# A change to a kernel

A Trainium2 kernel in raw Bass. Each change is traced through the code before it is run; then its result is given, and at the end why.

## The inputs

From the reference program:

~~~python
kernel_name = 'mk_decoder_preln_d4_seqx_r8_040d6f'
~~~

The reference program's inputs, by name, type and shape:

~~~text
x: float32 [8, 128, 128]
ctx_1024: float32 [8, 128, 128]
mask_BxS2_bf1: bool [8, 128]
L0_attn_ln_w: float32 [128]
L0_attn_ln_b: float32 [128]
L0_attn_W_in: float32 [128, 512]
L0_attn_conv_w: float32 [256, 1, 4]
L0_attn_conv_b: float32 [256]
L0_attn_W_xproj: float32 [256, 136]
L0_attn_W_dt: float32 [8, 256]
L0_attn_b_dt: float32 [256]
L0_attn_A_log: float32 [256, 64]
L0_attn_D: float32 [256]
L0_attn_W_out: float32 [256, 128]
L0_xattn_W_q: float32 [128, 128]
L0_xattn_W_kv: float32 [128, 256]
L0_xattn_W_c: float32 [128, 128]
L0_ffn_gate_weight: float32 [8, 128]
L0_ffn_w_gate: float32 [8, 64, 128]
L0_ffn_w_up: float32 [8, 64, 128]
L0_ffn_w_down: float32 [8, 128, 64]
L0_ffn_ws_gate: float32 [128, 128]
L0_ffn_ws_up: float32 [128, 128]
L0_ffn_ws_down: float32 [128, 128]
L1_attn_qkv_w: float32 [384, 128]
L1_attn_qkv_b: float32 [384]
L1_attn_proj_w: float32 [128, 128]
L1_attn_proj_b: float32 [128]
L1_attn_rel_pos_emb: float32 [255, 128]
L1_xattn_W: float32 [128, 256]
L1_xattn_b: float32 [128]
L1_ffn_Wg: float32 [128, 16]
L1_ffn_bg: float32 [16]
L1_ffn_bias: float32 [16]
L1_ffn_W1: float32 [16, 128, 256]
L1_ffn_b1: float32 [16, 256]
L1_ffn_W2: float32 [16, 256, 128]
L1_ffn_b2: float32 [16, 128]
L2_attn_wq: float32 [128, 128]
L2_attn_wk: float32 [128, 32]
L2_attn_wv: float32 [128, 32]
L2_attn_wo: float32 [128, 128]
L2_xattn_w_sim: float32 [384]
L2_xattn_b_sim: float32 [1]
L2_xattn_W_qv: float32 [512, 128]
L2_xattn_b_qv: float32 [128]
L2_ffn_ln1_w: float32 [128]
L2_ffn_ln1_b: float32 [128]
L2_ffn_ln2_w: float32 [128]
L2_ffn_ln2_b: float32 [128]
L2_ffn_Wqkv: float32 [128, 384]
L2_ffn_bqkv: float32 [384]
L2_ffn_Wo: float32 [128, 128]
L2_ffn_bo: float32 [128]
L2_ffn_gate_W: float32 [128, 8]
L2_ffn_fc1_w: float32 [8, 512, 128]
L2_ffn_fc1_b: float32 [8, 512]
L2_ffn_fc2_w: float32 [8, 128, 512]
L2_ffn_fc2_b: float32 [8, 128]
L3_attn_W_attn: float32 [128, 256]
L3_attn_b_attn: float32 [256]
L3_attn_W_k2: float32 [128, 128]
L3_attn_b_k2: float32 [128]
L3_attn_W_proj: float32 [128, 128]
L3_attn_b_proj: float32 [128]
L3_xattn_Wq: float32 [128, 128]
L3_xattn_bq: float32 [128]
L3_xattn_Wk: float32 [128, 128]
L3_xattn_bk: float32 [128]
L3_xattn_Wv: float32 [128, 128]
L3_xattn_bv: float32 [128]
L3_xattn_Wo: float32 [128, 128]
L3_xattn_bo: float32 [128]
L3_ffn_shared_up: float32 [512, 128]
L3_ffn_shared_gate: float32 [512, 128]
L3_ffn_shared_down: float32 [128, 512]
L3_ffn_routed_up: float32 [7, 512, 128]
L3_ffn_routed_gate: float32 [7, 512, 128]
L3_ffn_routed_down: float32 [7, 128, 512]
L3_ffn_router_w: float32 [7, 128]
~~~

## The kernel

This version passes the check below. Parts that the changes do not touch are left out, as marked.

~~~python
from contextlib import ExitStack
import numpy as np
import concourse.bass as bass
from concourse import mybir
F32 = mybir.dt.float32
BF16 = mybir.dt.bfloat16
U8 = mybir.dt.uint8
U32 = mybir.dt.uint32
I32 = mybir.dt.int32
ACT = mybir.ActivationFunctionType
ALU = mybir.AluOpType
AX = mybir.AxisListType
B, S, D = 8, 128, 128
# ... lines 14 to 29 left out
        self.sem, self.n, self.i, self.k = sem, 0, None, 0
# ... lines 31 to 47 left out
        self.sem, self.n, self.base = sem, 0, 0
# ... lines 49 to 51 left out
    def at(self, n):
        return self.base + n
class Ring:
    def __init__(self, sem, depth, spare=0):
        self.sem, self.depth, self.spare = sem, depth, spare
# ... lines 57 to 62 left out
    table, at = {}, 0
# ... lines 64 to 93 left out
class Model:
    def __init__(self, nc, ctx, dram):
# ... lines 96 to 132 left out
        self.normed, self.turned = sem("normed"), sem("turned")
# ... lines 134 to 151 left out
        self.sb, self.sem = sb, sem
# ... lines 153 to 167 left out
        at, n = ROWS_AT[name]
# ... lines 169 to 214 left out
class Norm:
# ... lines 216 to 224 left out
    def emit(self, block, complete=None):
# ... lines 226 to 228 left out
        def copy_turned(engine, half):
# ... lines 230 to 235 left out
            elif weight is None:
# ... lines 237 to 240 left out
        def _(dve):
# ... lines 242 to 258 left out
            dve.wait_ge(m.turned, 2 * n + 1)
# ... lines 260 to 267 left out
        def _(pe):
            pe.wait_ge(m.stats_ready, 2 * n + 1)
            keep_awake(nc, m, ps[:, HALF:], 8)
            for b in range(B):
                pe.wait_ge(m.normed, n * B + b + 1)
                t = nc.tensor.transpose(ps[:, b * S:(b + 1) * S], dst[:, b, :], m.w("ident"))
                if b % 4 == 3:
                    t.then_inc(m.turned, 1)
# ... lines 276 to 278 left out
        def _(act):
            act.wait_ge(m.turned, 2 * n + 2)
# ... lines 281 to 331 left out
        self.bank = {(0, 0): PT[0], (1, 0): PT[1], (0, 1): PO, (1, 1): back, (2, 0): scores[2], (2, 1): scores[3]}
# ... lines 333 to 339 left out
    def at(self, j, half):
        return self.order.index((j, half)) + 1
# ... lines 342 to 377 left out
        self.nc.scalar.activation(self.out(j, half), self.flat(self.bank[j, half]), ACT.Identity, bias=self.parts[j][3]
                                  ).then_inc(self.ready.sem, self.ready.by(1))
# ... lines 380 to 392 left out
        self.nc.vector.tensor_copy(m.V[:, :, :, 0:DH], m.XN[:].rearrange("p b (h d) -> p b h d", h=H)
                                   ).then_inc(self.values_ready.sem, self.values_ready.by(2))
    def set_spare(self):
        m = self.m
        for at, value in ((slice(DH, DH + 1), 1.0), (slice(DH + 1, None), 0.0)):
            self.nc.gpsimd.memset(m.V[:, :, :, at], value).then_inc(self.spare_set.sem, self.spare_set.by(1))
    def wait_ready(self, engine, j, half):
        if self.turn and (j, half) == (0, 0):
            engine.wait_ge(self.queries_added.sem, self.queries_added.at(1))
        else:
            engine.wait_ge(self.ready.sem, self.ready.at(self.ready_order.index((j, half)) + 1))
    def wait_values(self, pe, half):
        pe.wait_ge(self.values_ready.sem, self.values_ready.at(half + 1))
        if self.fresh and half == 0:
            pe.wait_ge(self.spare_set.sem, self.spare_set.at(2))
class Output:
    def __init__(self, nc, m, weight, bias_row=None, bias_times=1.0, target=None, norm=None):
        self.nc, self.m, self.weight, self.bias_row, self.bias_times = nc, m, weight, bias_row, bias_times
        self.Y = m.X if target is None else target
        self.norm = norm or (m.X, m.XN)
    def enter(self, call, ctx, sb, scores, PT):
        m = self.m
        self.OT = sb("OT", [D, T])
        self.turned_bank, self.sum_bank = scores[0:2], scores[2:4]
        self.turned, self.copied, self.projected = m.tally("o_turned"), m.tally("o_copied"), m.tally("o_projected")
        self.stage = Norm(self.nc, m, ctx, *self.norm, ps=PT[:].rearrange("p k j s -> p (k j s)"))
    def turn(self, b):
        t = self.nc.tensor.transpose(self.turned_bank[b // 4][:, b % 4, :], self.m.O[:, b, :], self.m.w("ident"))
        if b in (3, 6, 7):
            t.then_inc(self.turned.sem, self.turned.by(1))
    def copy(self, act, k):
        first, last = ((0, 4), (4, 7), (7, 8))[k]
        act.wait_ge(self.turned.sem, self.turned.at(k + 1))
        in_ = self.turned_bank[first // 4][:, first % 4:first % 4 + last - first, :]
        out = self.OT[:, first * S:last * S].rearrange("p (b s) -> p b s", s=S)
        self.nc.scalar.activation(out, in_, ACT.Copy).then_inc(self.copied.sem, self.copied.by(1))
    def project(self, b):
        t = self.nc.tensor.matmul(self.sum_bank[b // 4][:, b % 4, :], self.OT[:, b * S:(b + 1) * S], self.weight,
                                  start=True, stop=True)
        if b % 4 == 3:
            t.then_inc(self.projected.sem, self.projected.by(1))
    def wait_copied(self, pe, k):
        pe.wait_ge(self.copied.sem, self.copied.at(k + 1))
    def add_bias(self):
        self.m.dve_steps.inc(self.nc.vector.scalar_tensor_tensor(
            out=self.Y[:], in0=bcast_mid(self.bias_row, B), scalar=self.bias_times, in1=self.Y[:], op0=ALU.mult,
            op1=ALU.add))
    def add(self, dve, half):
        dve.wait_ge(self.projected.sem, self.projected.at(half + 1))
        if half == 0:
            dve.wait_ge(self.m.dve_steps.sem, self.m.dve_steps.n)
        bs = slice(4 * half, 4 * half + 4)
        return self.m.dve_steps.sem, self.m.dve_steps.inc(
            self.nc.vector.tensor_tensor(self.Y[:, bs, :], self.Y[:, bs, :], self.sum_bank[half], ALU.add))
def attend(nc, m, QT, KT, O, bias, beside=None, inputs=None, output=None, mixed=None):
    call = m.n_attn
    m.n_attn += 1
    U0, B0 = call * B * NG, call * B
    UNITS = B * NG
    with ExitStack() as ctx:
        sb = lambda name, shape, dt=F32: ctx.enter_context(nc.sbuf_tensor(f"{name}_a{call}", shape, dt))
        ps = lambda name, shape: ctx.enter_context(nc.psum_tensor(f"{name}{call}", shape, F32))
        KH = [sb(f"KH{i}", [D, HG, S]) for i in range(2)]
        shifted = [sb(f"shifted{i}", [S, HG, S]) for i in range(4)]
        PTs = [sb(f"PTs{i}", [S, HG, S]) for i in range(4)]
        POs = [sb(f"POs{i}", [128, NG, S]) for i in range(2)]
        nmax, rsum = sb("nmax", [S, 4, HG]), sb("rsum", [S, 2, H])
        score_banks = [ps(f"scores{i}_", [S, HG, S]) for i in range(4)]
        scores = [bank[:] for bank in score_banks]
        PTw = ps("PT", [S, 2, HG, S])
        PT = [PTw[:, i, :, :] for i in range(2)]
        PO_bank, back_bank = ps("PO", [128, NG, S]), ps("back", [S, NG, 128])
        PO, back = PO_bank[:], back_bank[:]
        if inputs is not None:
            inputs.enter(call, sb, scores, PT, PO, back)
        if output is not None:
            output.enter(call, ctx, sb, scores, PTw)
        block = ctx.enter_context(nc.Block())
        ident = m.w("ident")
        turned = inputs is not None and inputs.turn
# ... lines 473 to 480 stand in the diff
                    inputs.wait_ready(pool, 1, b // 4)
                nc.gpsimd.tensor_tensor(KH[b % 2][:], bcast_mid(KT[:, b * S:(b + 1) * S], HG),
                                        bcast_last(m.w("head_mask"), S), ALU.mult).then_inc(m.kh_ready, 1)
            if turned:
                inputs.add(pool, 1, 0)
            mask_keys(0)
            if inputs is not None and inputs.fresh:
                inputs.set_spare()
# ... lines 489 to 496 stand in the diff
            def add_bias(u):
                if u >= 4:
                    pe.wait_ge(m.exped, U0 + u - 3)
                elif u >= 2 and inputs is not None:
                    if inputs.v_source is not None:
                        pe.wait_ge(inputs.values_ready.sem, inputs.values_ready.at(u - 1))
                    else:
                        inputs.wait_ready(pe, 2, u - 2)
                for k, (w, x) in enumerate(bias(u % NG, u // NG)):
                    nc.tensor.matmul(scores[u % 4], w, x, start=(k == 0), stop=False)
            def score(u):
                g, b = u % NG, u // NG
                rows = slice(32 * g, 32 * g + 32)
                if g == 0:
                    pe.wait_ge(m.kh_ready, B0 + b + 1)
                    if inputs is not None and b % 4 == 0:
                        inputs.wait_ready(pe, 0, b // 4)
                nc.tensor.matmul(scores[u % 4], QT[rows, b * S:(b + 1) * S], KH[b % 2][rows, :, :], start=False,
                                 stop=True).then_inc(m.scored, 1)
            def turn(u):
                pe.wait_ge(m.exped, U0 + u + 1)
                if u >= 2:
                    pe.wait_ge(m.pt_copied, U0 + u - 1)
                elif turned:
                    pe.wait_ge(inputs.taken.sem, inputs.taken.at(inputs.at(0, 1)))
                for j in range(HG):
                    t = nc.tensor.transpose(PT[u % 2][:, j, :], shifted[u % 4][:, j, :], ident)
                t.then_inc(m.p_turned, 1)
            def weigh(u):
                g, b = u % NG, u // NG
                pe.wait_ge(m.pt_copied, U0 + u + 1)
                if g == 0 and b >= 1:
                    pe.wait_ge(m.po_copied, B0 + b)
                if g == 0 and inputs is not None:
                    if b == 0 and turned:
                        pe.wait_ge(inputs.taken.sem, inputs.taken.at(inputs.at(1, 1)))
                    elif b == 0:
                        inputs.wait_ready(pe, 0, 1)
                    if b % 4 == 0:
                        inputs.wait_values(pe, b // 4)
                for j in range(HG):
                    t = nc.tensor.matmul(PO[32 * j:32 * j + 32, g, :], m.V[:, b, g * HG + j, :], PTs[u % 4][:, j, :],
                                         start=True, stop=True)
                t.then_inc(m.weighed, 1)
            def turn_back(b):
                pe.wait_ge(m.po_copied, B0 + b + 1)
                if b >= 1:
                    pe.wait_ge(m.out_done, B0 + b)
                elif inputs is not None and not turned:
                    inputs.wait_ready(pe, 1, 1)
                for g in range(NG):
                    t = nc.tensor.transpose(back[:, g, :], POs[b % 2][:, g, :], ident)
                t.then_inc(m.turned_back, 1)
            if inputs is not None:
                for j, half in inputs.early:
                    inputs.product(pe, j, half)
                if inputs.v_source is not None:
                    for half in range(2):
                        inputs.values(half)
            for u in (0, 1):
                add_bias(u)
            if turned:
                inputs.product(pe, 0, 1)
            for u in (0, 1):
                score(u)
            for u in (2, 3):
                add_bias(u)
            for u in (2, 3):
                score(u)
            if inputs is not None and not turned:
                inputs.product(pe, 0, 1)
            for u in range(0, UNITS, 2):
                turn(u)
                turn(u + 1)
                if u + 4 < UNITS:
                    add_bias(u + 4)
                    add_bias(u + 5)
                if u == 0 and inputs is not None:
                    inputs.product(pe, 1, 1)
                if u % NG == 2 and u >= NG:
# ... lines 577 to 606 left out
        def _(dve):
# ... lines 608 to 631 left out
            if turned:
# ... lines 633 to 636 left out
            elif inputs is not None and inputs.v_bias is not None:
# ... lines 638 to 641 left out
            for u in range(0, UNITS, 2):
                copy(u)
                copy(u + 1)
                if u == 0 and turned:
# ... lines 646 to 655 left out
        def _(act):
# ... lines 657 to 670 left out
            if inputs is not None and not turned:
# ... lines 672 to 676 left out
            for u in range(0, UNITS, 2):
                exp(u)
                exp(u + 1)
                if u in (0, 2) and inputs is not None and not turned:
# ... lines 681 to 698 left out
        py = ctx.enter_context(nc.psum_tensor(f"tail_y{n}", [S, B, D], F32))
# ... lines 700 to 735 left out
        py = ctx.enter_context(nc.psum_tensor(f"sum_y{m.n_proj}", [S, B, D], F32))
# ... lines 737 to 958 left out
def scan_block(nc, m, u, gate, delta, du, A_pairs, D_order, B2, C2, Cz, du_stored, spread):
# ... lines 960 to 962 left out
    with ExitStack() as ctx:
# ... lines 964 to 971 left out
        py = decay[2][:].rearrange("p s i t -> p (s i) t")
# ... lines 973 to 984 left out
        table_summed, table_turned, table_copied, table_stored = (
            m.sem(f"table_{n}") for n in ("summed", "turned", "copied", "stored"))
        gated, widened, loaded_first = m.sem("mamba_gated"), m.sem("mask_widened"), m.sem("loaded_first")
# ... lines 988 to 1029 left out
        def _(pe):
# ... lines 1031 to 1088 left out
            for p in range(TILES // 2 + 5):
# ... lines 1090 to 1098 left out
                if p == TILES // 2 + 3:
                    pe.wait_ge(gated, 2)
# ... lines 1101 to 1103 left out
                if p == TILES // 2 + 4:
                    pe.wait_ge(gated, 4)
# ... lines 1106 to 1118 left out
            pe.wait_ge(gated, 5)
# ... lines 1120 to 1163 left out
        def gate_at(dve, c, first, end):
            at = slice(first * S, end * S)
            dve.wait_ge(y_copied, IC * (end - 1) + c + 1)
            nc.vector.tensor_tensor(du[:, c, at], du[:, c, at], gate[:, c, at], ALU.mult).then_inc(gated, 1)
# ... lines 1168 to 1199 left out
class Route:
# ... lines 1201 to 1211 left out
    def emit(self, block):
# ... lines 1213 to 1217 left out
        def _(dve):
# ... lines 1219 to 1224 left out
            elif kind == "softmax_all":
# ... lines 1226 to 1282 left out
        def _(act):
# ... lines 1284 to 1286 left out
            elif kind == "softmax_all":
# ... lines 1288 to 1293 left out
def sparse_stage(nc, m, layer, routed, FC, kind, func, weights, source, rows=(), b2=None, gated=False, last=False,
# ... lines 1295 to 1300 left out
    F = FC * 128
    down = 2 * F if gated else F
    WIDTH = down + F + (0 if gated else FC)
    UPS, HIDS, LAG = (2, 3, 1) if gated else (3, 4, 2)
    TURNS = 2 if gated else 1
    XTS = 3
    BESIDE = 2 * FC if gated else 0
# ... lines 1308 to 1310 left out
    with ExitStack() as ctx:
        sb = lambda name, shape, dt=F32: ctx.enter_context(nc.sbuf_tensor(f"{name}_s{call}", shape, dt))
        bank = lambda name: ctx.enter_context(nc.psum_tensor(f"{name}_s{call}", [128, HALF], F32))
        sem = lambda name: m.tally(name)
# ... lines 1315 to 1323 left out
        hid = [sb(f"hid{i}", [128, FC, 128]) for i in range(HIDS)]
# ... lines 1325 to 1327 left out
        G = [bank(f"G{i}") for i in range(UPS)]
        turned_ps = [bank(f"turned{i}") for i in range(TURNS)]
        Y = [bank(f"Y{i}") for i in range(2)]
        if gated:
# ... lines 1332 to 1334 left out
            shared_hid = [m.pos_bias[:].rearrange("p (c x) s -> p c (x s)", c=FC), sb("shared_hid", [128, FC, HALF])[:]]
            shared_loaded, shared_down = sem("shared_loaded"), sem("shared_down")
# ... lines 1337 to 1340 left out
        begun = sem("begun")
# ... lines 1342 to 1345 left out
        scattered, last_scattered = sem("scattered"), sem("last_scattered")
# ... lines 1347 to 1349 left out
        turned, turned_copied, up_done, acted, hid_ready = (
            sem(n) for n in ("turned", "turned_copied", "up_done", "acted", "hid_ready"))
# ... lines 1352 to 1354 left out
        hidden = hid_ready if gated else acted
# ... lines 1356 to 1362 left out
            residual_added = sem("residual_added")
            @block.gpsimd
            def _(pool):
                nc.gpsimd.tensor_tensor(m.X[:], m.X[:], residual[:], ALU.add).then_inc(residual_added.sem, residual_added.by(1))
        route.emit(block)
        @block.sync
        def _(sp):
            def fetch(j):
                e = sp.value_load(expert_i[0:1, j:j + 1], min_val=0, max_val=E - 1)
                if j >= DEEP:
                    sp.wait_ge(downed.sem, downed.at(j - DEEP + 1))
                sp.dma_start(W[j % DEEP], weights[bass.ds(e, 1)].squeeze(0)).then_inc(w_loaded[j % DEEP].sem, w_loaded[j % DEEP].by(16))
            if gated:
                sp.dma_start(shared[:], weights[E]).then_inc(shared_loaded.sem, shared_loaded.by(16))
            sp.wait_ge(listed.sem, listed.at(1))
            for j in range(min(DEEP, NB)):
                fetch(j)
            sp.wait_ge(scattered.sem, scattered.at(16 * 12))
            sp.wait_ge(last_scattered.sem, last_scattered.at(16 * 4))
            for q, js in enumerate(GROUPS):
                rows = slots[js[0] * 128:(js[-1] + 1) * 128, :].rearrange("(j p) d -> p j d", p=128)
                sp.dma_start(xs[:, js[0]:js[-1] + 1, :], rows).then_inc(slots_loaded[q].sem, slots_loaded[q].by(16))
            for j in range(DEEP, NB):
                fetch(j)
            sp.wait_ge(returned.sem, returned.at(16 * NB))
            for half in range(2):
                for k in range(2):
                    rows = m.dram["results"][k * T + half * HALF:k * T + (half + 1) * HALF, :]
                    sp.dma_start(back[:, k, halves[half], :], rows.rearrange("(b t) d -> t b d", t=S)
                                 ).then_inc(brought[half].sem, brought[half].by(16))
            if last:
                for half in range(2):
                    sp.wait_ge(combined.sem, combined.at(half + 1))
                    sp.dma_start(m.dram["out"][:, halves[half], :], m.X[:, halves[half], :]).then_inc(m.stored, 16)
        @block.gpsimd
        def _(pool):
            nc.gpsimd.tensor_copy(rows_out[:, :, :, D].bitcast(I32), m.w("numbers").rearrange("p (k b) -> p k b", k=2)
                                  ).then_inc(numbered.sem, numbered.by(1))
            pool.wait_ge(m.slots_set, 48)
            pool.wait_ge(numbered.sem, numbered.at(1))
            pool.wait_ge(copied_out.sem, copied_out.at(2))
            pool.wait_ge(weight_set.sem, weight_set.at(1))
            pool.wait_ge(placed.sem, placed.at(1))
            for b in range(B):
                for k in range(2):
                    g = k * B + b
                    done = scattered if b < 6 else last_scattered
                    nc.gpsimd.indirect_dma_start(slots, bass.IndirectOffsetOnAxis(ap=slot_i[:, g:g + 1], axis=0),
                                                 rows_out[:, k, b, :], None).then_inc(done.sem, done.by(16))
            for j in range(NB):
                pool.wait_ge(y_weighed.sem, y_weighed.at(j + 1))
                number = xs[:, j, D:D + 1].bitcast(I32)
                nc.gpsimd.indirect_dma_start(results, bass.IndirectOffsetOnAxis(ap=number, axis=0), xs[:, j, 0:D], None
                                             ).then_inc(returned.sem, returned.by(16))
        @block.tensor
        def _(pe):
            def turn(q):
                pe.wait_ge(slots_loaded[q].sem, slots_loaded[q].at(16))
                if q >= TURNS:
                    pe.wait_ge(turned_copied.sem, turned_copied.at(q - TURNS + 1))
                for j in GROUPS[q]:
                    t = nc.tensor.transpose(turned_ps[q % TURNS][:, j % 4 * 128:(j % 4 + 1) * 128], xs[:, j, 0:D],
                                            m.w("ident"))
                t.then_inc(turned.sem, turned.by(1))
            def up(j):
                u = BESIDE + j
                pe.wait_ge(w_loaded[j % DEEP].sem, w_loaded[j % DEEP].at(16 * (j // DEEP + 1)))
                pe.wait_ge(turned_copied.sem, turned_copied.at(j // 4 + 1))
                if u >= UPS:
                    pe.wait_ge(hidden.sem, hidden.at(u - UPS + 1))
                x = XT[j // 4 % XTS][:, j % 4 * 128:(j % 4 + 1) * 128]
                for fc in range(FC):
                    at = slice(fc * 128, (fc + 1) * 128)
                    t = nc.tensor.matmul(G[u % UPS][:, at], W[j % DEEP][:, at], x, start=True, stop=True)
                for fc in range(FC if gated else 0):
                    at = slice(fc * 128, (fc + 1) * 128)
                    t = nc.tensor.matmul(U[u % UPS][:, at], W[j % DEEP][:, F + fc * 128:F + (fc + 1) * 128], x,
                                         start=True, stop=True)
                t.then_inc(up_done.sem, up_done.by(1))
            def to_down(j):
                pe.wait_ge(hidden.sem, hidden.at(BESIDE + j + 1))
                if j >= 2:
                    pe.wait_ge(y_weighed.sem, y_weighed.at(j - 1))
                for fc in range(FC):
                    t = nc.tensor.matmul(Y[j % 2][:, 0:D], hid[j % HIDS][:, fc, :],
                                         W[j % DEEP][:, down + fc * 128:down + (fc + 1) * 128],
                                         start=(fc == 0), stop=(fc == FC - 1))
                t.then_inc(downed.sem, downed.by(1))
            def shared_up(u):
                half, fc = u // FC, u % FC
                if u >= UPS:
                    pe.wait_ge(hid_ready.sem, hid_ready.at(u - UPS + 1))
                for ps, at in ((G, fc * 128), (U, F + fc * 128)):
                    t = nc.tensor.matmul(ps[u % UPS][:], shared[:, at:at + 128], m.XNT[:, cols(half)], start=True,
                                         stop=True)
                t.then_inc(up_done.sem, up_done.by(1))
            def shared_to_down(half):
                pe.wait_ge(hid_ready.sem, hid_ready.at(FC * (half + 1)))
                for b in range(B // 2):
                    for fc in range(FC):
                        t = nc.tensor.matmul(four(Y[half])[:, b, :], shared_hid[half][:, fc, b * S:(b + 1) * S],
                                             shared[:, down + fc * 128:down + (fc + 1) * 128],
                                             start=(fc == 0), stop=(fc == FC - 1))
                t.then_inc(shared_down.sem, shared_down.by(1))
            if gated:
                pe.wait_ge(shared_loaded.sem, shared_loaded.at(16))
                for u in range(UPS):
                    shared_up(u)
            pe.wait_ge(steps.sem, route.onehot_value)
            chosen = onehot[:].rearrange("p e g -> p (e g)")
# ... lines 1473 to 1485 stand in the diff
                    t = nc.tensor.transpose(norm.ps[0:EP, b * S:(b + 1) * S], comb[:, b, :], m.w("ident"))
                    if b % 4 == 3:
                        t.then_inc(comb_turned.sem, comb_turned.by(1))
                for b in range(B):
                    if b % 4 == 0:
                        pe.wait_ge(comb_copied.sem, comb_copied.at(b // 4 + 1))
                    t = nc.tensor.matmul(four(G[b // 4])[:, b % 4, :], combT[:, b * S:(b + 1) * S], b2, start=True,
                                         stop=True)
                    if b % 4 == 3:
                        t.then_inc(b2_done.sem, b2_done.by(1))
                pe.wait_ge(begun.sem, begun.at(2))
            pe.wait_ge(scattered.sem, scattered.at(16 * 12))
            for i in range(4 if gated else 14):
                nc.tensor.matmul(Y[1][:], m.identb[:], m.q_mask[:, 0:4 * S], start=True, stop=True)
            turn(0)
            for j in range(NB):
                up(j)
                if j % 4 == 1 and j // 4 + 1 < len(GROUPS):
                    turn(j // 4 + 1)
                if j >= LAG:
                    to_down(j - LAG)
            for j in range(NB - LAG, NB):
                to_down(j)
        @block.scalar
        def _(act):
            for k in range(2):
                nc.scalar.activation(rows_out[:, k, :, 0:D], source[:], ACT.Copy).then_inc(copied_out.sem, copied_out.by(1))
            m.load_table(act, func)
            if gated:
                for u in range(BESIDE + NB):
                    act.wait_ge(up_done.sem, up_done.at(u + 1))
                    if u >= 2:
                        act.wait_ge(hid_ready.sem, hid_ready.at(u - 1))
                    nc.scalar.activation(silu[u % 2][:], G[u % UPS][:], func).then_inc(acted.sem, acted.by(1))
            else:
                for half in range(2):
                    act.wait_ge(comb_turned.sem, comb_turned.at(half + 1))
                    nc.scalar.activation(combT[:, cols(half)], norm.ps[0:EP, cols(half)], ACT.Copy
                                         ).then_inc(comb_copied.sem, comb_copied.by(1))
                for j in range(NB):
                    act.wait_ge(up_done.sem, up_done.at(j + 1))
                    if j >= HIDS:
                        act.wait_ge(downed.sem, downed.at(j - HIDS + 1))
                    for fc in range(FC):
                        t = nc.scalar.activation(hid[j % HIDS][:, fc, :], G[j % UPS][:, fc * 128:(fc + 1) * 128], func,
                                                 bias=W[j % DEEP][:, down + F + fc:down + F + fc + 1])
                    t.then_inc(acted.sem, acted.by(1))
        @block.vector
        def _(dve):
            iota = m.w("iota16")
            nc.vector.tensor_copy(rows_out[:, :, :, D + 1], route.wt[:].rearrange("p b k -> p k b")
                                  ).then_inc(weight_set.sem, weight_set.by(1))
            seen3 = seen[:].rearrange("p (e g) -> p e g", g=16)
            dve.wait_ge(ranked.sem, ranked.at(1))
            steps.done(dve, nc.vector.tensor_tensor_scan(seen[:], m.run_on[:, 0:N], rank[:, 0:N], 0.0, ALU.mult, ALU.add))
            steps.done(dve, nc.vector.scalar_tensor_tensor(
                out=count[:], in0=bcast_mid(iota, EP), scalar=128.0, in1=bcast_last(seen3[:, :, 15], 16), op0=ALU.mult,
                op1=ALU.is_lt))
            steps.done(dve, nc.vector.tensor_reduce(blocks[:], count[:], AX.X, ALU.add))
            steps.done(dve, nc.vector.tensor_tensor_scan(ends[:], m.run_on[:, 256:256 + EP], blocks[:], 0.0, ALU.mult,
                                                         ALU.add))
            steps.done(dve, nc.vector.tensor_tensor(first[:], ends[:], blocks[:], ALU.subtract))
            steps.done(dve, nc.vector.scalar_tensor_tensor(
                out=place[:], in0=bcast_last(first[:], 16), scalar=128.0, in1=seen3, op0=ALU.mult, op1=ALU.add))
            steps.done(dve, nc.vector.tensor_tensor(
                place[:], place[:], rank[:, N:2 * N].rearrange("p (e g) -> p e g", g=16), ALU.add))
            steps.done(dve, nc.vector.tensor_tensor(place[:], place[:], onehot[:], ALU.mult))
            steps.done(dve, nc.vector.tensor_reduce(slot[:], place[:].rearrange("p e g -> p g e"), AX.X, ALU.add))
            nc.vector.tensor_copy(slot_i[:], slot[:]).then_inc(placed.sem, placed.by(1))
            steps.done(dve, nc.vector.tensor_tensor(past[:], bcast_last(m.w("iota128")[0:1, 0:NB], EP),
                                                    bcast_mid(ends[0:1, :], NB), ALU.is_ge))
            steps.done(dve, nc.vector.tensor_reduce(expert[:], past[:], AX.X, ALU.add))
            nc.vector.tensor_scalar(expert_i[:], expert[:], float(E - 1), None, ALU.min).then_inc(listed.sem, listed.by(1))
            def gate(u, out):
                dve.wait_ge(acted.sem, acted.at(u + 1))
                nc.vector.tensor_tensor(out, silu[u % 2][:], U[u % UPS][:], ALU.mult).then_inc(hid_ready.sem, hid_ready.by(1))
            def copy_turned(q):
                n = len(GROUPS[q]) * 128
                dve.wait_ge(turned.sem, turned.at(q + 1))
                if q >= XTS:
                    dve.wait_ge(up_done.sem, up_done.at(BESIDE + 4 * (q - XTS + 1)))
                out, in_ = XT[q % XTS][:, 0:n], turned_ps[q % TURNS][:, 0:n]
                if affine is None:
                    t = nc.vector.tensor_scalar(out, in_, m.run_on[:, 1:2], None, ALU.mult)
                else:
                    t = nc.vector.tensor_scalar(out, in_, affine[0], affine[1], ALU.mult, ALU.add)
                t.then_inc(turned_copied.sem, turned_copied.by(1))
            def weigh(j):
                dve.wait_ge(downed.sem, downed.at(j + 1))
                nc.vector.tensor_scalar(xs[:, j, 0:D], Y[j % 2][:, 0:D], xs[:, j, D + 1:D + 2], None,
                                        ALU.mult).then_inc(y_weighed.sem, y_weighed.by(1))
            def begin(half, done):
                dve.wait_ge(done.sem, done.at(half + 1))
                x = m.X[:, halves[half], :]
                source = Y if gated else G
                nc.vector.tensor_tensor(x, x, four(source[half]), ALU.add).then_inc(begun.sem, begun.by(1))
# ... lines 1582 to 1590 stand in the diff
                v = steps.inc(nc.vector.tensor_tensor(part[:], oh[:, 1], bcast_last(route.wt[:, :, 1], EP), ALU.mult))
                dve.wait_ge(steps.sem, v)
                nc.vector.tensor_tensor(comb[:], comb[:], part[:], ALU.add).then_inc(comb_ready.sem, comb_ready.by(1))
                if residual is not None:
                    dve.wait_ge(residual_added.sem, residual_added.at(1))
                begin(0, b2_done)
                begin(1, b2_done)
            copy_turned(0)
            for j in range(NB):
                if gated:
                    if j >= HIDS:
                        dve.wait_ge(downed.sem, downed.at(j - HIDS + 1))
                    gate(BESIDE + j, hid[j % HIDS][:].rearrange("p c s -> p (c s)"))
                if j >= LAG + 1:
                    weigh(j - LAG - 1)
                if j % 4 == 1 and j // 4 + 1 < len(GROUPS):
                    copy_turned(j // 4 + 1)
            for j in range(NB - LAG - 1, NB):
                weigh(j)
        def combine(dve, half):
            dve.wait_ge(brought[half].sem, brought[half].at(32))
            x = m.X[:, halves[half], :]
            steps.done(dve, nc.vector.tensor_tensor(x, x, back[:, 0, halves[half], :], ALU.add))
            nc.vector.tensor_tensor(x, x, back[:, 1, halves[half], :], ALU.add).then_inc(combined.sem, combined.by(1))
            return combined.sem, combined.at(half + 1)
        if last:
            @block.vector
            def _(dve):
                for half in range(2):
                    combine(dve, half)
        else:
            norm.emit(block, combine)
def ffn0_stage(nc, m):
    C, EC = 5, 4
    units = [(c, half) for c in range(C) for half in range(2)]
    spreads = [(c, half) for c in range(EC) for half in range(2)]
    cols = lambda half: slice(half * HALF, (half + 1) * HALF)
    with ExitStack() as ctx:
        sb = lambda name, shape, dt=F32: ctx.enter_context(nc.sbuf_tensor(f"{name}_f0", shape, dt))
        comb, combT = sb("comb", [S, B, 8]), sb("combT", [128, T])
        hid, up = sb("hid", [128, C, T]), sb("up", [128, C, T])
        wg, wu, wd = (m.w(f"L0f_{k}") for k in "gud")
        at = lambda c: slice(c * 128, (c + 1) * 128)
        hid_ready, spread_done, spread_used = (m.sem(n) for n in ("f0_hidden", "f0_spread", "f0_spread_used"))
        with ExitStack() as inner:
            psum = lambda name: [inner.enter_context(nc.psum_tensor(f"{name}_f0_{i}", [128, HALF], F32))
                                 for i in range(2)]
            G, U, P = psum("G"), psum("U"), psum("P")
            route = Route(nc, m, inner, 8, m.w("L0f_router"), "sigmoid", comb[:])
            block = inner.enter_context(nc.Block())
            base_p, base_e = m.n_proj, m.n_evac
            m.n_proj += len(units)
            m.n_evac += len(units)
            k = m.n_turn
            m.n_turn += 2
            route.emit(block)
            @block.tensor
            def _(pe):
                for u, (c, half) in enumerate(units):
                    if u >= 2:
                        pe.wait_ge(m.evac, base_e + u - 1)
                    for ps, w in ((G, wg), (U, wu)):
                        t = nc.tensor.matmul(ps[u % 2][:], w[:, at(c)], m.XNT[:, cols(half)], start=True, stop=True)
                    t.then_inc(m.proj, 1)
                    if u == 5:
                        pe.wait_ge(m.dve_steps.sem, route.comb_value)
                        for b in range(B):
                            t = nc.tensor.transpose(P[b // 4][0:8, b % 4 * S:(b % 4 + 1) * S], comb[:, b, :],
                                                    m.w("ident"))
                            if b % 4 == 3:
                                t.then_inc(m.comb_turned, 1)
                pe.wait_ge(m.comb_copied, k + 2)
                for u, (c, half) in enumerate(spreads):
                    if u >= 2:
                        pe.wait_ge(spread_used, u - 1)
                    nc.tensor.matmul(P[u % 2][:], m.w("L0f_sel")[:, at(c)], combT[:, cols(half)], start=True,
                                     stop=True).then_inc(spread_done, 1)
            @block.scalar
            def _(act):
                for u, (c, half) in enumerate(units):
# ... lines 1671 to 1694 left out
def cross_attention0(nc, m):
    m.V = m.sb("V", [S, B, H, 32])
    m.pos_parts = [m.sb(f"pos_part{k}", [S, H, S], BF16) for k in range(3)]
    with ExitStack() as ctx:
# ... lines 1699 to 1706 left out
        def split_bias(pool, k):
# ... lines 1708 to 1711 left out
            elif k < 4:
# ... lines 1713 to 1717 left out
        attend(nc, m, QT, KT, m.O, bias=hidden, beside=split_bias, inputs=inputs, output=Output(nc, m, m.w("L0x_o")))
# ... lines 1719 to 2005 left out
def ffn3_stage(nc, m):
    sparse_stage(nc, m, "L3f", 7, 4, "softmax_all", ACT.Silu, m.dram["L3f_w"], m.XN, gated=True, last=True)
# ... lines 2008 to 2029 left out
    for name, (at, n) in table.items():
# ... lines 2031 to 2040 left out
    row, at = 32 * g + 8 * q + 4 * j + r, 64 * j + 32 * (g // 2) + 8 * q + 4 * (g % 2) + r
# ... lines 2042 to 2084 left out
    both = np.where((f == 0) | (f == S // 2), 1.0, 2.0)[:, None] / S
# ... lines 2086 to 2175 left out
~~~

## The check

Each version is built for the chip and then run in the instruction-level simulator with its race detector on. The run must end, and the outputs must be finite and agree with the reference within bounds. A version can fail by a data race, a semaphore race, a deadlock, NaN or inf, wrong values, a read of memory that it has not written, or a refusal by the build. The simulator fills memory that was never written with NaN and refuses most reads of bytes that still belong to an earlier tile.

## Change 1, to the kernel above

~~~diff
--- before.py
+++ after.py
@@ -473,8 +473,6 @@
         @block.gpsimd
         def _(pool):
             def mask_keys(b):
-                if beside is not None and b >= 2:
-                    beside(pool, b - 2)
                 if b >= 2:
                     pool.wait_ge(m.scored, U0 + (b - 1) * NG)
                 if inputs is not None and b % 4 == 0:
@@ -489,8 +487,12 @@
             mask_keys(1)
             if turned:
                 inputs.add(pool, 0, 1)
+            mask_keys(2)
+            if turned:
                 inputs.add(pool, 1, 1)
-            for b in range(2, B):
+            for b in range(3, B):
+                if beside is not None:
+                    beside(pool, b - 3)
                 mask_keys(b)
         @block.tensor
         def _(pe):
@@ -1473,13 +1475,10 @@
             nc.tensor.matmul(rank[:, 0:N], m.onesb[:], chosen, start=True, stop=True)
             nc.tensor.matmul(rank[:, N:2 * N], m.not_earlierb[:], chosen, start=True, stop=True).then_inc(ranked.sem, ranked.by(1))
             if gated:
-                for u in range(UPS, 6):
+                for u in range(UPS, 2 * FC):
                     shared_up(u)
-                shared_to_down(0)
-                for u in range(6, 2 * FC):
-                    shared_up(u)
-                shared_to_down(1)
-                pe.wait_ge(begun.sem, begun.at(2))
+                for half in range(2):
+                    shared_to_down(half)
             else:
                 pe.wait_ge(comb_ready.sem, comb_ready.at(1))
                 for b in range(B):
@@ -1582,9 +1581,8 @@
             if gated:
                 for u in range(2 * FC):
                     gate(u, shared_hid[u // FC][:, u % FC, :])
-                    if u == 5:
-                        begin(0, shared_down)
-                begin(1, shared_down)
+                for half in range(2):
+                    begin(half, shared_down)
             else:
                 oh = onehot[:].rearrange("p e (k b) -> p k b e", k=2)
                 v = steps.inc(nc.vector.tensor_tensor(comb[:], oh[:, 0], bcast_last(route.wt[:, :, 0], EP), ALU.mult))
~~~

### Trace

1. The hunks.
- Hunk 1: `beside(pool, b - 2)` leaves `mask_keys`. Touches the GpSimd queue and the argument `k` of `split_bias`.
- Hunk 2: `mask_keys(2)` moves ahead of `inputs.add(pool, 1, 1)`. The loop runs over `range(3, B)` and calls `beside(pool, b - 3)`. Touches `KH`, `KT`, `scored`, `kh_ready`, `pos_parts`.
- Hunk 3: gated PE path. `shared_up` 2..7 run in one go, then `shared_to_down(0)` and `(1)`. `pe.wait_ge(begun.sem, begun.at(2))` is removed. Touches banks `G`, `U`, `Y[0]`, `Y[1]`, and `hid_ready`, `shared_down`, `begun`.
- Hunk 4: gated DVE path. Both `begin` calls follow all eight `gate` calls. Touches `Y`, `m.X`, `begun`.

2. Calls of `beside`. With B = 8, the old loop gave b = 2..7, so k = 0..5. The new loop gives b = 3..7, so k = 0..4. The call with k = 5 is gone. `split_bias` prints only `elif k < 4:`, and `pos_parts` has three members. Whether k = 5 emits anything lies in lines 1708 to 1717, which are left out, so this cannot be settled from the printed code.

3. `mask_keys(2)` ahead of `inputs.add(pool, 1, 1)`. It keeps `pool.wait_ge(m.scored, U0 + (b - 1) * NG)`, that is U0 + NG, before it overwrites `KH[0]`. Can those scores depend on the add that now follows?
- `turn_back` and `u % NG == 2` point to NG = 4, so the wait needs scores 0..3.
- These need `kh_ready` B0 + 1 from `mask_keys(0)` and `wait_ready(pe, 0, 0)`, which in the turned case is `queries_added.at(1)`. `add_bias` 2 and 3 need the values or part 2.
- All four are issued before the `turn` loop, and `inputs.product(pe, 1, 1)` comes only inside that loop at u == 0. An add for (1, 1) cannot come before its product, so scores 0..3 cannot need it. No cycle forms.
- `mask_keys(2)` reads `KT[:, 256:384]`, in half 0, filled before `mask_keys(0)`. The add for (1, 1) still precedes `mask_keys(4)`, whose `b % 4 == 0` test waits for half 1.
- The body of `inputs.add` is left out.

4. `kh_ready` still rises once per b, for 0, 1, 2, then 3..7, eight in all. The waits `B0 + b + 1` are met as before.

5. Gated constants from `ffn3_stage`: FC = 4, UPS = 2, HIDS = 3, LAG = 1, BESIDE = 8. `shared_up(u)` for u ≥ 2 waits `hid_ready.at(u - 1)`.
- u = 2 needs gate 0, u = 5 needs gate 3, u = 7 needs gate 5.
- `gate(u)` waits `acted.at(u + 1)`. ACT waits `up_done.at(u + 1)` and `hid_ready.at(u - 1)`.
- The chain is complete through u = 7, and reuse of `G[u % 2]` and `U[u % 2]` stays guarded.
- `shared_to_down(0)` waits `hid_ready.at(4)` and `shared_to_down(1)` waits `hid_ready.at(8)`. No `begin` stands before gate 7 on DVE any more, so both values arrive, and `shared_down` reaches 1 and then 2. There is no deadlock.

6. `begin(half, shared_down)` waits `done.at(half + 1)` and then reads `four(source[half])`, with `source = Y if gated else G`. The read of each bank is ordered after the matmuls that fill it. While `begin(0)` reads `Y[0]`, PE writes `Y[1]`, a separate `bank(...)` of [128, HALF] fp32. Read after write is closed.

7. The removed wait `begun.at(2)` told PE that DVE had finished reading `Y[0]` and `Y[1]`. What writes those banks next on PE? After `shared_to_down(1)` the queue holds:
- `pe.wait_ge(scattered.sem, scattered.at(16 * 12))`
- `for i in range(4 if gated else 14): nc.tensor.matmul(Y[1][:], m.identb[:], m.q_mask[:, 0:4 * S], start=True, stop=True)`

These four matmuls overwrite all 512 columns of `Y[1]` on all partitions, which is the bank `begin(1)` reads. The other `pe.wait_ge(begun.sem, begun.at(2))` sits after the `b2` matmuls at the indentation of the `else` branch, so the gated path does not run it.

8. Does `scattered` order these matmuls after `begin(1)`?
- `scattered` is raised by the indirect DMAs on GpSimd for b < 6, twelve times 16 = 192.
- Those DMAs wait on `slots_set`, `numbered`, `copied_out`, `weight_set` and `placed`.
- On DVE, `weight_set` is raised by the first copy and `placed` by `tensor_copy(slot_i[:], slot[:])`. Both are issued before the first `gate`, and so before either `begin`.
- `copied_out` comes from ACT's two opening copies, and `numbered` from GpSimd itself. `slots_set` is set in lines left out. No scatter follows a `begin`.

Meeting `scattered.at(192)` therefore tells PE nothing about `begin(1)`. Its last knowledge of DVE is `hid_ready.at(8)`, gate 7, which precedes both `begin` calls.

9. The schedule. PE finishes `shared_to_down(1)` and raises `shared_down` to 2. If the scatters have landed, PE passes its wait and writes `Y[1]` at once, while DVE has just been released to read it. If they land later, the two accesses miss each other by timing alone, and no semaphore relates them. The Trainium skill, "PSUM — Partial Sum Buffer", states that the hardware does not arbitrate between two engines on one bank and quadrant, that colliding reads return wrong data, and that PSUM must be guarded by bank with semaphores. The PE write of `Y[1]` and the DVE read in `begin(1)` are unordered: a write-after-read race.

10. `Y[0]`. Its next writer is `to_down(0)`, which follows `up(0)` and `up(1)`. `up(0)` waits `turned_copied.at(1)`, raised on completion of `copy_turned(0)`, issued on DVE after both `begin` calls. That wait stands between `begin(0)` and the write. `to_down(1)` into `Y[1]` lies behind the same wait, so only the four filler matmuls are exposed.

11. `m.X`. The two `begin` calls are now neighbours on DVE, and they update `halves[0]` and `halves[1]` from different banks, so their bytes are disjoint. `combine` comes far later, behind `brought[half].at(32)`. `begun` still rises twice, and in the gated path it now has no printed waiter, which leaves no wait unmet. No allocation, shape or operand type changes, so nothing new meets the build.

12. Weighing. The missing order between `begin(1)` and the filler matmuls into `Y[1]` is present on every schedule in `ffn3_stage`, since it follows from the semaphore graph and not from timing. The lost `beside(pool, 5)` call sits earlier in the kernel, and it could fail first by an unwritten read or an unmet wait, but only if unseen lines give k = 5 work to do. It ranks below the fault the printed lines show. The forecast is a data race on PSUM bank `Y[1]`, reported by the race detector.

Verdict before the run: it fails with a data race (chance of passing: 6 in 100).

### Result

The version failed with a data race.

~~~text
PsumBankConflict: PSUM bank conflict (core 0): PE WRITE(Y1_s2) and the earlier DVE READ(Y1_s2) both use PSUM bank 5, partitions 0-31, and nothing orders them: the earlier instruction is DVE instruction #1415 and engine PE is only synchronized with DVE instructions through #1413.
Prior Instruction I-17317 : DVE TensorTensor wait:S[moe_shared_down]>=2 out=[dt.float32@X_set+512:[[1024, 128], [1, 512]]] in=[dt.float32@X_set+512:[[1024, 128], [1, 512]], dt.float32@Y1_s2_set:[[512, 128], [1, 512]]] op=AluOpType.add  update:S[moe_begun]++1
Current Instruction I-16768 :  PE Matmult wait:S[moe_scattered]>=576 out=[dt.float32@Y1_s2_set:[[512, 128], [1, 512]]] in=[dt.bfloat16@q_mask_set:[[1024, 128], [1, 512]], dt.bfloat16@identb_set:[[128, 128], [1, 128]]] start_tensor_calc=True stop_tensor_calc=True tile_size=(128, 128) tile_position=(0, 0) 
~~~

## Trying a fix

Step 7 of the trace found this fault, and step 9 its race: the message's PE Matmult into Y1_s2, waiting moe_scattered>=576, is the filler, and DVE TensorTensor #1415 is begin(1), beyond #1413. PE needs `begun.at(2)` back before the fillers, after both `shared_to_down` calls.

~~~diff
--- before.py
+++ after.py
@@ -1480,4 +1480,5 @@
                 for half in range(2):
                     shared_to_down(half)
+                pe.wait_ge(begun.sem, begun.at(2))
             else:
                 pe.wait_ge(comb_ready.sem, comb_ready.at(1))
~~~

The restored wait holds the four filler matmuls until both begin calls have read Y[0] and Y[1]. It cannot deadlock: each begin needs only gates 0 to 7 and shared_down, all fed before the wait on PE. The regrouped gates and downs stay as the change made them. The run reached the last stage, so the earlier attention edits likely hold; wrong values from the dropped beside call remain the main risk. Chance of passing: 88 in 100.

The patched version passed the check.

The run confirms that the restored wait removes the reported conflict and that no second fault in the check was hidden behind it; the patched version was not run on a chip. The patch cures the fault: the filler matmuls now follow both `begin` reads. It gives up the overlap of these fillers with `begin`, and takes back one deleted line. The regrouped gates and the attention edits stay, and no run tested them alone.

## Why change 1 failed

In the earlier kernel `pe.wait_ge(begun.sem, begun.at(2))` protected the filler matmuls into `Y[1]`: each `begin` raises `begun` when its instruction completes, so the count of 2 tells PE that both banks have been read.

The rule comes from the Trainium skill, "PSUM — Partial Sum Buffer": two engines on one bank and quadrant need a semaphore between them. A chip could be harmed when the scatters land early enough for the fillers to meet or precede the read. An overlap raises `PSUM_COLLISION`, and a late read would add the filler product into `m.X`.

The trace in hindsight. Steps 7 to 9 decided it: they named the removed `begun.at(2)`, the filler matmuls and `begin(1)`, the pair in the message.

Step 2 rested on left-out lines of `split_bias`. The patched version also lacks the call with k = 5 and keeps the moved `mask_keys(2)`, so the doubts of steps 2, 3 and 12 are settled for the check. Step 3 inferred NG = 4 and did not have the body of `inputs.add`. Step 10 rests on DVE completing its instructions in issue order, and nothing shown contradicts it. The patched version waits on `begun` before those writes, so its run does not test that closure by itself.

To carry over. When a PE wait on another engine's read of a PSUM bank is removed, list every later PE write to that bank, filler matmuls included. For the first one, check that a remaining wait is raised at or after the read's completion.
